# A change to a kernel

A Trainium2 kernel in raw Bass. Each change is traced through the code before it is run; then its result is given, and at the end why.

## The inputs

From the reference program:

~~~python
kernel_name = 'mk_seq_postln_d2_jaxref_r8_6058c7'
~~~

The reference program's inputs, by name, type and shape:

~~~text
L0_attn_resid: float32 [2, 2048, 128]
L0_attn_norm_w: float32 [128]
L0_attn_skip_w: float32 [256, 128]
L0_attn_in_w: float32 [256, 128]
L0_attn_conv_w: float32 [256, 1, 4]
L0_attn_conv_b: float32 [256]
L0_attn_Wd1: float32 [64, 256]
L0_attn_Wd2_w: float32 [256, 64]
L0_attn_Wd2_b: float32 [256]
L0_attn_WB: float32 [16, 256]
L0_attn_WC: float32 [16, 256]
L0_attn_A_log: float32 [256, 16]
L0_attn_W_D: float32 [256]
L0_attn_out_w: float32 [128, 256]
L0_ffn_weight: float32 [128, 128]
L0_ffn_bias: float32 [128]
L0_ffn_delta_w: float32 [128, 4]
L0_ffn_delta_act: float32 [1]
L1_attn_ln_gamma: float32 [128]
L1_attn_ln_beta: float32 [128]
L1_attn_Wq: float32 [128, 1024]
L1_attn_Wk: float32 [128, 1024]
L1_attn_Wv: float32 [128, 1024]
L1_attn_Wo: float32 [1024, 128]
L1_ffn_router_w: float32 [128, 8]
L1_ffn_router_b: float32 [8]
L1_ffn_sw1: float32 [128, 256]
L1_ffn_sb1: float32 [256]
L1_ffn_sw2: float32 [256, 128]
L1_ffn_sb2: float32 [128]
L1_ffn_rw1: float32 [8, 128, 256]
L1_ffn_rb1: float32 [8, 256]
L1_ffn_rw2: float32 [8, 256, 128]
L1_ffn_rb2: float32 [8, 128]
~~~

## The kernel

This version passes the check below. Parts that the changes do not touch are left out, as marked.

~~~python
from contextlib import ExitStack
import numpy as np
import concourse.bass as bass
from concourse import mybir
F32 = mybir.dt.float32
F32R = mybir.dt.float32r
BF16 = mybir.dt.bfloat16
U32 = mybir.dt.uint32
ALU = mybir.AluOpType
ACT = mybir.ActivationFunctionType
X_AXIS = mybir.AxisListType.X
P = 128
BANK = 512
BATCH, SEQ, D = 2, 2048, 128
TILES = SEQ // P
CHUNKS = SEQ // BANK
TPC = BANK // P
E, N, DDELTA, TAPS = 256, 16, 64, 4
EH = E // P
SCAN = 1024
SCANS = SEQ // SCAN
SLOTS = 2
# ... lines 23 to 27 left out
EXPERTS, HID = 8, 256
HH = HID // P
# ... lines 30 to 33 left out
def spread(ap, *dims):
    out = ap
    for _ in dims:
        out = out.unsqueeze(len(out.shape))
    return out.to_broadcast(list(ap.shape) + list(dims))
# ... lines 39 to 55 stand in the diff
    def __init__(self, engine, sem):
        self.engine, self.sem, self.n = engine, sem, 0
    def mark(self, ins):
        self.n += 1
        ins.then_inc(self.sem, 1)
    def wait(self):
        self.engine.wait_ge(self.sem, self.n)
# ... lines 63 to 94 left out
def square_act(nc, act, x, tmp, centred, squared, turn):
    act.wait_ge(centred, turn)
    nc.scalar.activation(tmp, x, ACT.Square).then_inc(squared, 1)
# ... lines 98 to 105 left out
def fp4_quantise(nc, st, x, blocks, amax, pow2, scale, gain, xs, pw, q, width=QBLOCK, scaled=None):
# ... lines 107 to 121 left out
def build(nc, ins, out):
    x_mid = [nc.dram_tensor(f"x_mid_{i}", (BATCH, SEQ, D), F32, kind="Internal").ap() for i in range(2)]
    with Phase(nc) as ph:
        ident = ph.sbuf("ident", [P, P])
        ident_bf = ph.sbuf("ident_bf", [P, P], BF16)
# ... lines 127 to 133 stand in the diff
                nc.gpsimd.memset(ones[:], 1.0).then_inc(made, 1)
                nc.gpsimd.memset(ident[:], 0.0).then_inc(made, 1)
                nc.gpsimd.memset(exponent[:], -0.5).then_inc(made, 1)
                pool.wait_ge(made, 3)
                nc.gpsimd.affine_select(out=ident[:], in_=ident[:], compare_op=ALU.not_equal, fill=1.0,
                                        base=0, pattern=[[-1, P]], channel_multiplier=1).then_inc(made, 1)
            @block.vector
            def _(dve):
                dve.wait_ge(made, 4)
                nc.vector.tensor_copy(ident_bf[:], ident[:]).then_inc(copied, 1)
# ... lines 144 to 151 stand in the diff
    return x[bass.ds(b, 1), c * BANK:(c + 1) * BANK, :].rearrange("a (t p) d -> p (a t) d", p=P)
def phase1(nc, ins, x_out, ident, ident_bf, ones, exponent, psum):
    with Phase(nc) as ph:
# ... lines 155 to 181 left out
        with Phase(nc) as su, nc.Block() as block:
# ... lines 183 to 185 left out
            step, w_quantised, w_turned = (su.sem(s) for s in ("step", "w_quantised", "w_turned"))
            loads = [
# ... lines 188 to 203 left out
            def _(sp):
                for dst, src in loads[0::2]:
                    sp.dma_start(dst, src).then_inc(weights, 16)
            @block.gpsimd
            def _(pool):
                nc.gpsimd.memset(pick_f[:], 0.0).then_inc(memset, 1)
                pool.wait_ge(memset, 1)
                for r in range(2):
                    nc.gpsimd.affine_select(out=pick_f[:], in_=pick_f[:], compare_op=ALU.not_equal, fill=1.0,
                                            base=-2 * N * r, pattern=[[-1, 2 * N], [0, P]],
                                            channel_multiplier=1).then_inc(picked, 1)
                    pool.wait_ge(picked, r + 1)
            @block.scalar
            def _(act):
                for dst, src in loads[1::2]:
                    act.dma_start(dst, src).then_inc(weights, 16)
                act.wait_ge(weights, 16 * len(loads))
                st = Steps(act, act_done)
                st.link(nc.scalar.activation(decay[:], decay[:], ACT.Exp))
                for d, g in ((delta_w, gain_w), (delta_act, gain_act)):
                    st.link(nc.scalar.activation(g[:], d[:], ACT.Tanh, scale=4.0))
                    st.link(nc.scalar.activation(g[:], g[:], ACT.Exp, scale=0.5 * LN2))
                act.wait_ge(picked, 2)
                st.link(nc.scalar.copy(pick[:], pick_f[:]))
# ... lines 228 to 249 left out
            def _(pe):
                pe.wait_ge(w_quantised, 1)
                nc.tensor.transpose(psum[:, 0:D], qw[:, 0, :], ident[:]).then_inc(w_turned, 1)
        nc.all_engine_barrier(sems_to_clear=sem_range(su.sems))
        resid = ph.sbuf("resid", [P, TILES, D])
        work = ph.sbuf("work", [P, TILES, D])
# ... lines 256 to 262 left out
        bc_rows = nc.dram_tensor("bc_rows", (2 * N, SEQ), F32, kind="Internal").ap()
# ... lines 264 to 267 left out
def mixer_inputs(nc, ph, ins, b, m):
    resid, work, xnT, xcT, gate, delta, dx, bc = (m[k] for k in "resid work xnT xcT gate delta dx bc".split())
    in_wT, taps, tap_wT, skip_wT, bcd_wT, d2_wT = (m[k] for k in "in_wT taps tap_wT skip_wT bcd_wT d2_wT".split())
    conv_b, d2_b, norm_w, stat, psum, ident, bc_rows = (m[k] for k in "conv_b d2_b norm_w stat psum ident bc_rows".split())
    PIECE = 2 * BANK
# ... lines 273 to 275 left out
    with Phase(nc) as su, nc.Block() as block:
# ... lines 277 to 279 left out
        loaded, step, var_ready, rstd_rough, normed, turned, xn_ready = (
# ... lines 281 to 289 left out
        def _(sp):
            for c in range(CHUNKS):
                sp.dma_start(resid[:, c * TPC:(c + 1) * TPC, :], tokens(ins["resid"], b, c)).then_inc(loaded, 16)
            sp.wait_ge(rows_done, CHUNKS)
            sp.dma_start(bc_rows, rows[:]).then_inc(rows_stored, 16)
            sp.wait_ge(rows_stored, 16)
        @block.gpsimd
        def _(pool):
            nc.gpsimd.memset(xnT[:, 0:TAPS - 1], 0.0).then_inc(xn_ready, 1)
# ... lines 299 to 427 left out
    nc.all_engine_barrier(sems_to_clear=sem_range(su.sems))
def by_pool(i, h):
    return h == 1 and i % 2 == 1
def mixer_scan(nc, m):
    xcT, gate, delta, dx, bc, carry, decay, w_d, pick, psum, ident, bc_rows, work, xnT = (
        m[k] for k in "xcT gate delta dx bc carry decay w_d pick psum ident bc_rows work xnT".split())
# ... lines 434 to 436 left out
    with Phase(nc) as su:
# ... lines 438 to 450 left out
        items = [(s, n) for s in range(SCANS) for n in range(N)]
# ... lines 452 to 454 left out
        with nc.Block() as block:
            @block.sync
            def _(sp):
                for i in range(len(items)):
                    if by_pool(i, 1):
                        k = pooled(i)
                        if k >= SLOTS:
                            sp.wait_ge(fed_by_pool, k - SLOTS + 1)
                        sp.dma_start(b_sb[:, k % SLOTS, :], row(i, 0)).then_inc(b_loaded[k % SLOTS], 16)
                    if i >= C_SLOTS:
                        sp.wait_ge(seen_ready, i - C_SLOTS + 1)
                    sp.dma_start(c_sb[:, i % C_SLOTS, :], row(i, 1)).then_inc(c_loaded[i % C_SLOTS], 16)
# ... lines 467 to 500 left out
            def _(act):
                for i, (s, n) in enumerate(items):
                    cols = slice(s * SCAN, (s + 1) * SCAN)
                    for h in range(EH):
# ... lines 505 to 511 left out
                        nc.scalar.activation(dst, delta[:, h, cols], ACT.Exp,
                                             scale=decay[:, h, n:n + 1]).then_inc(a_ready[h], 1)
# ... lines 514 to 520 left out
            def _(dve):
# ... lines 522 to 546 left out
                def finish(s):
                    cols = slice(s * SCAN, (s + 1) * SCAN)
# ... lines 549 to 592 left out
        nc.all_engine_barrier(sems_to_clear=sem_range(su.sems))
def mixer_output(nc, x_out, b, m):
    resid, work, dx, out_wT, stat, gain_act, ffn_parts, ffn_bias, psum, ident_bf, six, two = (
        m[k] for k in "resid work dx out_wT stat gain_act ffn_parts ffn_bias psum ident_bf six two".split())
    with Phase(nc) as su:
# ... lines 598 to 602 left out
        projected, step, act_step, var_ready, rstd_rough, factors, normed, normed_act = (
            su.sem(s) for s in "projected step act_step var_ready rstd_rough factors normed normed_act".split())
        quantised, turned, turned_sb, multiplied, stored, scaled, biased = (
# ... lines 606 to 608 left out
        with nc.Block() as block:
# ... lines 610 to 629 left out
            def _(dve):
                st = Steps(dve, step)
                flat = lambda ap: ap.rearrange("p t d -> p (t d)")
                for c in range(CHUNKS):
                    dve.wait_ge(projected, TPC * (c + 1))
                    cols = slice(c * BANK, (c + 1) * BANK)
# ... lines 636 to 651 left out
                for c in range(CHUNKS):
                    dve.wait_ge(multiplied, TPC * (c + 1))
                    cols = slice(c * BANK, (c + 1) * BANK)
# ... lines 655 to 658 left out
            def _(pool):
                pool.wait_ge(scaled, 1)
                nc.gpsimd.tensor_tensor(resid[:], resid[:], ffn_bias[:].unsqueeze(1).to_broadcast([P, TILES, D]),
                                        ALU.add).then_inc(biased, 1)
            @block.sync
            def _(sp):
                for c in range(CHUNKS):
                    sp.wait_ge(normed, HALF + (c + 1) * TPC // 2)
                    sp.wait_ge(normed_act, HALF + (c + 1) * TPC // 2)
                    sp.dma_start(tokens(x_out, b, c), resid[:, c * TPC:(c + 1) * TPC, :]).then_inc(stored, 16)
                sp.wait_ge(stored, 16 * CHUNKS)
            @block.scalar
            def _(act):
                nc.scalar.preload_act_table_set(EXP_LN)
                st = Steps(act, act_step)
# ... lines 674 to 680 stand in the diff
        stat = ph.sbuf("stat2", [P, 4, TILES])
        six = ph.sbuf("six2", [P, TILES, 6])
        two = ph.sbuf("two2", [P, TILES, 2])
# ... lines 684 to 686 left out
        w_o = ph.sbuf("w_o", [P, 2, D])
# ... lines 688 to 693 left out
        row_ones = ph.sbuf("row_ones", [P, P], F32R)
        quarters = ph.sbuf("quarters", [P, 2, 2, PAIR_MAXES])
        o_raw = ph.sbuf("o_raw", [P, BANK])
# ... lines 697 to 712 stand in the diff
                    st.link(nc.vector.memset(zero_one[:, 0:1], 0.0))
                    st.link(nc.vector.memset(zero_one[:, 1:2], 1.0))
                    for i in range(2):
                        nc.vector.tensor_copy(row_shift[:, i, :], zero_one[:, 0:1].to_broadcast([P, BANK])).then_inc(filled, 1)
                    nc.vector.tensor_copy(row_ones[:], zero_one[:, 0:1].to_broadcast([P, P])).then_inc(filled, 1)
                    dve.wait_ge(filled, 3)
                    for h in range(2):
                        nc.vector.tensor_copy(row_ones[64 * h:64 * h + 2, :],
# ... lines 721 to 735 stand in the diff
        with nc.Block() as block:
            @block.sync
            def _(sp):
                for c in range(CHUNKS):
                    sp.dma_start(xa[:, c * TPC:(c + 1) * TPC, :], tokens(x_in, b, c)).then_inc(loaded, 16)
                for pair in range(2):
                    for i, w in enumerate(("Wq", "Wk", "Wv")):
                        sp.dma_start(w_qkv[:, pair, i, :], ins[w][:, pair * P:(pair + 1) * P]).then_inc(weights, 16)
                    sp.dma_start(w_o[:, pair, :], ins["Wo"][pair * P:(pair + 1) * P, :]).then_inc(weights, 16)
                sp.wait_ge(weights, 128)
            @block.vector
            def _(dve):
                st = Steps(dve, step)
                dve.wait_ge(loaded, 16 * CHUNKS)
                gather_dve(nc, st, xa, six, 0, TILES)
                layer_norm_dve(nc, dve, st, xa, TILES, six, two, stat, var_ready, rstd_rough, factors, 1, normed)
                for c in range(CHUNKS):
                    dve.wait_ge(turned, c + 1)
                    nc.vector.tensor_scalar(xaT[:, c * BANK:(c + 1) * BANK], banks(psum, c), gamma[:, 0:1], beta[:, 0:1],
                                            ALU.mult, ALU.add).then_inc(turned_sb, 1)
                dve.wait_ge(turned_sb, CHUNKS)
            @block.scalar
            def _(act):
                nc.scalar.preload_act_table_set(EXP_LN)
                layer_norm_act(nc, act, Steps(act, act_step), xa, TILES, stat, var_ready, rstd_rough, factors, 1, normed_act)
            @block.tensor
            def _(pe):
                for c in range(CHUNKS):
                    pe.wait_ge(normed, (c + 1) * TPC // 2)
                    pe.wait_ge(normed_act, (c + 1) * TPC // 2)
                    for j in range(TPC):
                        last = nc.tensor.transpose(psum[:, c * BANK + j * P:c * BANK + (j + 1) * P], xa[:, c * TPC + j, :], ident[:])
                    last.then_inc(turned, 1)
        nc.all_engine_barrier(sems_to_clear=sem_range(su.sems))
KT = TILES
LIVE = 8
PAIR_MAXES = TPC * CHUNKS
AHEAD = 6
# ... lines 774 to 785 left out
        last = nc.tensor.matmul(max_banks[:, piece(h)], q[hi(h), c * BANK + j * P:c * BANK + (j + 1) * P],
                                k[hi(h), piece(quarter)], start=True, stop=True)
# ... lines 788 to 802 left out
def project(nc, dst, w, xaT, i):
    c = i % CHUNKS
    if i < 2 * CHUNKS:
        return nc.tensor.matmul(dst, w[:, 1 - i // CHUNKS, :], xaT[:, piece(c)], start=True, stop=True)
    for j in range(TPC):
        last = nc.tensor.matmul(dst[:, j * P:(j + 1) * P], xaT[:, (c * TPC + j) * P:(c * TPC + j + 1) * P], w[:, 2, :],
                                start=True, stop=True)
    return last
# ... lines 811 to 820 stand in the diff
         shift_psum, shift_read) = (su.sem(s) for s in (
            "step proj_psum rounded raw_ready rest_done_v rest_done_g v_read max_psum max_read shift_ready "
            "shift_psum shift_read").split())
        BY_V = CHUNKS
        steps = [(0, n) for n in range(PAIR_MAXES)] + [(1, n) for n in range(AHEAD)]
        AFTER = {2 * j + 1: j + CHUNKS + 1 for j in range(2 * CHUNKS - 1)}
        max_banks = lambda s: banks(psum, 4 + 2 * (s % 2), 2)
# ... lines 828 to 833 stand in the diff
                    old = i - 4
                    if 0 <= old < BY_V:
# ... lines 836 to 841 left out
                for s, (c, n) in enumerate(steps):
# ... lines 843 to 852 left out
            def _(pool):
                for i in range(BY_V, 2 * CHUNKS):
                    pool.wait_ge(rounded, i + 1)
                    pool.wait_ge(raw_ready, i - BY_V + 1)
                    rest_part(nc.gpsimd, raw[:, i - BY_V, :], qm, qr, i).then_inc(rest_done_g, 1)
                pool.wait_ge(rest_done_g, 2 * CHUNKS - BY_V)
            @block.scalar
            def _(act):
# ... lines 861 to 871 left out
                for h in range(2):
                    at = 64 * h
                    nc.scalar.copy(row_shift[at:at + 2, 0, :], psum[at:at + 2, 0:BANK]).then_inc(shift_read, 1)
# ... lines 875 to 878 left out
            def _(dve):
# ... lines 880 to 884 left out
                for s, (c, n) in enumerate(steps):
                    dve.wait_ge(max_psum, s + 1)
                    read_max(nc, quarters[:, c % 2], max_banks(s), n).then_inc(max_read, 1)
                    if s == PAIR_MAXES - 1:
                        dve.wait_ge(max_read, PAIR_MAXES)
# ... lines 890 to 896 stand in the diff
    o_raw, den_g, rec = (m[k] for k in "o_raw den_g rec".split())
    GC = PAIRS * CHUNKS
    units = [(g, kt) for g in range(GC) for kt in range(KT)]
    uses = []
    for u, (g, kt) in enumerate(units):
# ... lines 902 to 908 left out
        elif what is not None and g + CHUNKS < GC:
            uses.append((what, g, u))
    at_unit = {u: k for k, (what, g, u) in enumerate(uses)}
# ... lines 912 to 918 stand in the diff
        (weights, out_weight, step, max_psum, max_read, shift_ready, shift_read, s_psum, p_ready, pv_done, added_g,
         o_copied, rec_rough, rec_step, rec_ready, o_ready, rounded, bank7_full, bank7_free) = (
            su.sem(s) for s in (
                "weights out_weight step max_psum max_read shift_ready shift_read s_psum p_ready pv_done added_g "
                "o_copied rec_rough rec_step rec_ready o_ready rounded bank7_full bank7_free").split())
# ... lines 924 to 930 left out
        with nc.Block() as block:
            @block.sync
            def _(sp):
                for pair in range(PAIRS - 2):
                    to, cols = pair % 2, slice((pair + 2) * P, (pair + 3) * P)
                    if pair:
                        sp.wait_ge(bank7_full, use_of[2, CHUNKS * pair - 1] + 1)
                    for i, w in enumerate(("Wq", "Wk", "Wv")):
                        sp.dma_start(w_qkv[:, to, i, :], ins[w][:, cols]).then_inc(weights, 16)
                    sp.wait_ge(weights, 48 * (pair + 1))
                    sp.wait_ge(bank7_full, use_of["out", CHUNKS * pair + CHUNKS - 1] + 1)
                    sp.dma_start(w_o[:, to, :], ins["Wo"][cols, :]).then_inc(out_weight, 16)
                    sp.wait_ge(out_weight, 16 * (pair + 1))
            @block.tensor
            def _(pe):
# ... lines 946 to 954 left out
                def scores(u):
# ... lines 956 to 961 left out
                    keys, cols = slice(kt * P, (kt + 1) * P), piece(g % CHUNKS)
                    terms = [(km[:, keys], qm[:, cols]), (km[:, keys], qr[:, cols]), (kr[:, keys], qm[:, cols]),
# ... lines 964 to 1062 left out
            def _(pool):
                n = 0
                for u, (g, kt) in enumerate(units):
# ... lines 1066 to 1068 left out
                    src = flat(p[:, u % LIVE])
                    pool.wait_ge(p_ready, u + 1)
                    if kt == 1:
                        if g >= 2:
                            pool.wait_ge(bank7_full, use_of["den", g - 2] + 1)
                        first = flat(p[:, (u - 1) % LIVE])
                    else:
                        pool.wait_ge(added_g, n)
                        first = sums
# ... lines 1078 to 1081 left out
            def _(dve):
# ... lines 1083 to 1100 left out
                def add_outputs(k):
                    what, g, _ = uses[k]
                    cols = piece(g % CHUNKS)
# ... lines 1104 to 1128 left out
                        normalise(uses[at_unit[u - 4]][1])
                dve.wait_ge(bank7_free, len(uses))
        nc.all_engine_barrier(sems_to_clear=sem_range(su.sems))
# ... lines 1132 to 1138 stand in the diff
        den_psum, rec_rough, o_ready, out_psum, added = (
            su.sem(s) for s in "den_psum rec_rough o_ready out_psum added".split())
        den_bank, out_bank = banks(psum, 6), banks(psum, 7)
        with nc.Block() as block:
            @block.sync
            def _(sp):
                for c in range(CHUNKS):
                    sp.dma_start(x_tok[:, c * TPC:(c + 1) * TPC, :], tokens(x_in, b, c)).then_inc(loaded, 16)
                for c in range(CHUNKS):
                    sp.wait_ge(normed, (c + 1) * TPC // 2)
                    sp.wait_ge(normed_act, (c + 1) * TPC // 2)
                    sp.dma_start(tokens(x_out, b, c), x_tok[:, c * TPC:(c + 1) * TPC, :]).then_inc(stored, 16)
                sp.wait_ge(stored, 16 * CHUNKS)
# ... lines 1152 to 1166 left out
            def _(dve):
# ... lines 1168 to 1176 left out
                dve.wait_ge(loaded, 16 * CHUNKS)
                for c in range(CHUNKS):
                    dve.wait_ge(turned, c + 1)
                    cols = slice(c * BANK, (c + 1) * BANK)
# ... lines 1181 to 1184 left out
            def _(act):
                nc.scalar.preload_act_table_set(EXP_LN)
                st = Steps(act, act_step)
                act.wait_ge(den_psum, 1)
                st.link(nc.scalar.activation(rec[:], den_bank, ACT.Ln))
# ... lines 1190 to 1240 stand in the diff
        probs = ph.sbuf("probs", [P, TPC, EXPERTS])
# ... lines 1242 to 1257 stand in the diff
            turn_bank, small_bank = banks(psum, 6), banks(psum, 7)
            with nc.Block() as block:
# ... lines 1260 to 1278 stand in the diff
                    def turn_x(u):
# ... lines 1280 to 1285 stand in the diff
                    def route(u):
                        pe.wait_ge(turned_sb, u + 1)
                        if u:
                            pe.wait_ge(biased, u)
                        for j in range(TPC):
                            last = nc.tensor.matmul(small_bank[:, j * EXPERTS:(j + 1) * EXPERTS], xT[:, u % 2, j * P:(j + 1) * P],
                                                    router_w[:], start=True, stop=True)
                        last.then_inc(logits, 1)
                    def up(k):
# ... lines 1295 to 1303 stand in the diff
                        pe.wait_ge(hid_ready, HH * (k + 1))
                        if k >= 2:
# ... lines 1306 to 1311 stand in the diff
                                nc.tensor.matmul(dst, weightT[:, u % 2, j * P:(j + 1) * P], down_b[:], start=True, stop=False)
                            for h in range(HH):
                                last = nc.tensor.matmul(dst, hid[:, k % 2, h, j * P:(j + 1) * P], down_w[:, e, h, :],
# ... lines 1315 to 1320 stand in the diff
                        if k + 1 < len(steps):
# ... lines 1322 to 1333 stand in the diff
                def _(act):
                    def copy_x(u):
# ... lines 1336 to 1347 stand in the diff
                            act.wait_ge(down_psum, k - 1)
                        for h in range(HH):
                            nc.scalar.activation(hid[:, k % 2, h, :], up_bank(k)[:, h * BANK:(h + 1) * BANK], ACT.Gelu,
                                                 bias=up_b[:, e, h:h + 1]).then_inc(hid_ready, 1)
                        if e == 1 and u:
                            square_act(nc, act, mixed[:, (u - 1) % 2], work[:], centred, squared, u)
                        if e == W_TURN_AT + 1:
# ... lines 1355 to 1366 stand in the diff
                    wide = lambda ap: ap.unsqueeze(2).to_broadcast([P, TPC, EXPERTS])
                    mean, ss, y, t = (stat[:, i, 0:TPC] for i in range(4))
                    def bias(u):
                        dve.wait_ge(logits, u + 1)
                        st.link(nc.vector.tensor_tensor(probs[:], small_bank[:, 0:TPC * EXPERTS].rearrange("p (t e) -> p t e", e=EXPERTS),
                                                        router_b[:].unsqueeze(1).to_broadcast([P, TPC, EXPERTS]), ALU.add))
                        st.link(nc.vector.reduce_max(col[:, 0, :], probs[:], X_AXIS))
                        nc.vector.tensor_tensor(probs[:], probs[:], wide(col[:, 0, :]), ALU.subtract).then_inc(biased, 1)
                    def choose(u):
                        dve.wait_ge(exped, u + 1)
# ... lines 1377 to 1389 left out
                        if u >= 2:
                            dve.wait_ge(w_turned, u - 1)
                        nc.vector.tensor_tensor(weight[:, u % 2, :, 0:EXPERTS], mask[:], probs[:], ALU.mult).then_inc(weighted, 1)
                        dve.wait_ge(weighted, u + 1)
                    def centre(u):
                        m = mixed[:, u % 2]
                        st.link(nc.vector.reduce_sum(mean, m, X_AXIS))
                        st.link(nc.vector.tensor_scalar(mean, mean, 1.0 / D, None, ALU.mult))
                        nc.vector.tensor_tensor(m, m, spread(mean, D), ALU.subtract).then_inc(centred, 1)
                    def variance(u):
                        dve.wait_ge(squared, u + 1)
                        st.link(nc.vector.reduce_sum(ss, work[:], X_AXIS))
                        nc.vector.tensor_scalar(ss, ss, 1.0 / D, EPS, ALU.mult, ALU.add).then_inc(var_ready, 1)
                    def scale(u):
# ... lines 1404 to 1413 stand in the diff
                        if e < ALL - 1:
                            share = EXPERTS * u + e
                            if share >= 2:
                                dve.wait_ge(summed, share - 1)
                            nc.vector.tensor_tensor(part[:, e % 2], src, spread(weight[:, u % 2, :, e], D), ALU.mult).then_inc(down_read, 1)
                        else:
                            dve.wait_ge(summed, EXPERTS * (u + 1))
                            nc.vector.tensor_tensor(mixed[:, u % 2], mixed[:, u % 2], src, ALU.add).then_inc(down_read, 1)
                            dve.wait_ge(down_read, k + 1)
                            centre(u)
                        if u and e == 0:
# ... lines 1425 to 1441 stand in the diff
                        for e in range(EXPERTS):
                            pool.wait_ge(down_read, ALL * u + e + 1)
                            if e:
                                pool.wait_ge(summed, EXPERTS * u + e)
                            nc.gpsimd.tensor_tensor(mixed[:, u % 2], x[:, u % 2] if e == 0 else mixed[:, u % 2],
# ... lines 1447 to 1453 stand in the diff
        return np.ascontiguousarray(a)
    i = {k: np.asarray(v) for k, v in inputs.items()}
    return {
# ... lines 1457 to 1477 left out
    ins = {name[3:]: nc.dram_tensor(name, a.shape, mybir.dt.from_np(a.dtype), kind="ExternalInput").ap()
           for name, a in arrays.items()}
# ... lines 1480 to 1482 left out
~~~

## The check

Each version is built for the chip and then run in the instruction-level simulator with its race detector on. The run must end, and the outputs must be finite and agree with the reference within bounds. A version can fail by a data race, a semaphore race, a deadlock, NaN or inf, wrong values, a read of memory that it has not written, or a refusal by the build. The simulator fills memory that was never written with NaN and refuses most reads of bytes that still belong to an earlier tile. The race detector takes semaphore waits and drains, with what follows from them, as order. Queue order serves between TensorE's matmuls and transposes, except in the row-tile case below; on another engine it does not order a compute instruction's write after an earlier compute instruction's read, whatever the distance. It also counts as data races, when nothing orders them, two engines on one PSUM bank and 32-partition quadrant, reads included; two matmuls from different row tiles of one tiling mode into one bank and quadrant; and two Pool instructions in which different Q7 cores both read or both write the same 16 partitions, the cores being counted from each operand's start partition. A wait on an engine's compute instruction covers its earlier compute instructions. Most reads of SBUF or PSUM bytes last written under another tensor's name are refused, padding included.

## Change 1, to the kernel above

~~~diff
--- before.py
+++ after.py
@@ -39,17 +39,17 @@
 def sem_range(sems):
     return range(min(s.num for s in sems), max(s.num for s in sems) + 1)
 class Phase:
-    def __init__(self, nc):
-        self.nc, self.ctx, self.sems = nc, ExitStack(), []
+    def __init__(self, nc, tag=""):
+        self.nc, self.tag, self.ctx, self.sems = nc, tag, ExitStack(), []
     def __enter__(self):
         self.ctx.__enter__()
         return self
     def __exit__(self, *a):
         return self.ctx.__exit__(*a)
     def sbuf(self, name, shape, dt=F32):
-        return self.ctx.enter_context(self.nc.sbuf_tensor(name, shape, dt))
+        return self.ctx.enter_context(self.nc.sbuf_tensor(name + self.tag, shape, dt))
     def sem(self, name):
-        s = self.ctx.enter_context(self.nc.semaphore(name))
+        s = self.ctx.enter_context(self.nc.semaphore(name + self.tag))
         self.sems.append(s)
         return s
 class Steps:
@@ -127,7 +127,7 @@
         ones = ph.sbuf("ones", [P, P])
         exponent = ph.sbuf("exponent", [P, TPC])
         psum = ph.ctx.enter_context(nc.psum_tensor("psum", [P, 8 * BANK], F32))
-        made, copied = ph.sem("made"), ph.sem("copied")
+        made, copied, experts_loaded = ph.sem("made"), ph.sem("copied"), ph.sem("experts_loaded")
         with nc.Block() as block:
             @block.gpsimd
             def _(pool):
@@ -144,8 +144,10 @@
                 dve.wait_ge(copied, 1)
         shared = dict(ident=ident, ident_bf=ident_bf, ones=ones, exponent=exponent, psum=psum)
         phase1(nc, ins, x_mid[0], **shared)
-        phase2(nc, ins, x_mid[0], x_mid[1], **shared)
-        phase3(nc, ins, x_mid[1], out, **shared)
+        with Phase(nc) as late:
+            experts = expert_weights(late, ins, experts_loaded)
+            phase2(nc, ins, x_mid[0], x_mid[1], experts, **shared)
+            phase3(nc, ins, x_mid[1], out, experts, **shared)
 def banks(psum, first, count=1, parts=P):
     return psum[0:parts, first * BANK:(first + count) * BANK]
 def tokens(x, b, c):
@@ -674,7 +676,7 @@
                 for turn in (1, 2):
                     layer_norm_act(nc, act, st, resid, TILES, stat, *norm, turn, normed_act)
         nc.all_engine_barrier(sems_to_clear=sem_range(su.sems))
-def phase2(nc, ins, x_in, x_out, ident, ident_bf, ones, exponent, psum):
+def phase2(nc, ins, x_in, x_out, experts, ident, ident_bf, ones, exponent, psum):
     with Phase(nc) as ph:
         xaT = ph.sbuf("xaT", [P, SEQ])
         attnT = ph.sbuf("attnT", [P, SEQ])
@@ -697,16 +699,20 @@
         den_g = ph.sbuf("den_g", [P, 2, 2, BANK])
         rec = ph.sbuf("rec", [P, BANK])
         newt = ph.sbuf("newt", [P, BANK])
-        common = {k: x for k, x in locals().items() if k not in ("nc", "x_in", "x_out", "ins", "ph")}
+        common = {k: x for k, x in locals().items() if k not in ("nc", "x_in", "x_out", "ins", "ph", "experts")}
         with Phase(nc) as su:
             zero_one = su.sbuf("zero_one", [P, 2])
-            loaded, filled, constants, step = (su.sem(s) for s in ("loaded", "filled", "constants", "step"))
+            loaded, filled, cleared, step = (su.sem(s) for s in ("loaded", "filled", "cleared", "step"))
             with nc.Block() as block:
                 @block.sync
                 def _(sp):
                     sp.dma_start(gamma[:], ins["ln_gamma"]).then_inc(loaded, 16)
                     sp.dma_start(beta[:], ins["ln_beta"]).then_inc(loaded, 16)
                     sp.wait_ge(loaded, 32)
+                @block.gpsimd
+                def _(pool):
+                    nc.gpsimd.memset(experts["down_b"][:], 0.0).then_inc(cleared, 1)
+                    pool.wait_ge(cleared, 1)
                 @block.vector
                 def _(dve):
                     st = Steps(dve, step)
@@ -721,15 +727,15 @@
                                               zero_one[64 * h:64 * h + 2, 1:2].to_broadcast([2, P])).then_inc(filled, 1)
                     dve.wait_ge(filled, 5)
             nc.all_engine_barrier(sems_to_clear=sem_range(su.sems))
-        with nc.Fori(0, BATCH) as b:
+        for b in range(BATCH):
             attention_input(nc, ins, x_in, b, common)
-            attention_first(nc, common)
-            attention_pairs(nc, ins, common)
+            attention_first(nc, b, common, experts if b == 0 else None)
+            attention_pairs(nc, ins, b, common)
             attention_output(nc, x_in, x_out, b, common)
 def attention_input(nc, ins, x_in, b, m):
     xaT, attnT, stat, six, two, gamma, beta, psum, ident, w_qkv, w_o = (
         m[k] for k in "xaT attnT stat six two gamma beta psum ident w_qkv w_o".split())
-    with Phase(nc) as su:
+    with Phase(nc, f"_{b}") as su:
         xa = su.sbuf("xa", [P, TILES, D])
         loaded, step, act_step, var_ready, rstd_rough, factors, normed, normed_act, turned, turned_sb, weights = (
             su.sem(s) for s in "loaded step act_step var_ready rstd_rough factors normed normed_act turned turned_sb weights".split())
@@ -811,10 +817,10 @@
 def rest_part(engine, src, main, rest, i):
     c = piece(i % CHUNKS)
     return engine.tensor_tensor(rest[:, c], src, main[:, c].bitcast(F32), ALU.subtract)
-def attention_first(nc, m):
+def attention_first(nc, b, m, experts):
     xaT, w_qkv, w_o, v, k_main, k_rest, q_main, q_rest, row_shift, quarters, ident_bf, psum = (
         m[k] for k in "xaT w_qkv w_o v k_main k_rest q_main q_rest row_shift quarters ident_bf psum".split())
-    with Phase(nc) as su:
+    with Phase(nc, f"_{b}") as su:
         maxima = su.sbuf("maxima0", [P, 2 * TPC])
         shift = su.sbuf("shift0", [P, 2 * TPC, 2], BF16)
         (step, proj_psum, rounded, raw_ready, rest_done_v, rest_done_g, v_read, max_psum, max_read, shift_ready,
@@ -828,6 +834,11 @@
         raw = su.sbuf("raw", [P, 2 * CHUNKS - BY_V, BANK])
         km, kr, qm, qr = (t[:, 0] for t in (k_main, k_rest, q_main, q_rest))
         with nc.Block() as block:
+            if experts is not None:
+                @block.sync
+                def _(sp):
+                    for dst, src in experts["loads"]:
+                        sp.dma_start(dst, src).then_inc(experts["loaded"], 16)
             @block.tensor
             def _(pe):
                 def projection(i):
@@ -890,7 +901,7 @@
                         make_shift(nc, st, quarters[:, 0], maxima[:], shift).then_inc(shift_ready, 1)
                 dve.wait_ge(max_read, len(steps))
         nc.all_engine_barrier(sems_to_clear=sem_range(su.sems))
-def attention_pairs(nc, ins, m):
+def attention_pairs(nc, ins, b, m):
     xaT, attnT, w_qkv, w_o, v, k_main, k_rest, q_main, q_rest, ones, ident_bf, psum = (
         m[k] for k in "xaT attnT w_qkv w_o v k_main k_rest q_main q_rest ones ident_bf psum".split())
     row_shift, row_ones, quarters = (m[k] for k in "row_shift row_ones quarters".split())
@@ -912,7 +923,7 @@
     use_of = {(what, g): k for k, (what, g, u) in enumerate(uses)}
     max_units = [u for u, (g, kt) in enumerate(units) if max_step(g, kt)[0] < GC]
     adds = KT - 1
-    with Phase(nc) as su:
+    with Phase(nc, f"_{b}") as su:
         p = su.sbuf("p", [P, LIVE, 2, BANK])
         maxima = su.sbuf("maxima", [P, 2 * TPC])
         shift = su.sbuf("shift", [P, 2 * TPC, 2], BF16)
@@ -1132,7 +1143,7 @@
 def attention_output(nc, x_in, x_out, b, m):
     attnT, stat, six, two, psum, ident = (m[k] for k in "attnT stat six two psum ident".split())
     o_raw, den_g, rec, newt, w_o, ones = (m[k] for k in "o_raw den_g rec newt w_o ones".split())
-    with Phase(nc) as su:
+    with Phase(nc, f"_{b}") as su:
         x_tok = su.sbuf("x_tok", [P, TILES, D])
         loaded, step, act_step, var_ready, rstd_rough, factors, normed, normed_act, turned, stored = (
             su.sem(s) for s in "loaded step act_step var_ready rstd_rough factors normed normed_act turned stored".split())
@@ -1190,51 +1201,39 @@
                 nc.scalar.activation(rec[:], rec[:], ACT.Exp, scale=-1.0).then_inc(rec_rough, 1)
                 layer_norm_act(nc, act, st, x_tok, TILES, stat, var_ready, rstd_rough, factors, 1, normed_act)
         nc.all_engine_barrier(sems_to_clear=sem_range(su.sems))
-def phase3(nc, ins, x_in, out, ident, ident_bf, ones, exponent, psum):
-    ALL = EXPERTS + 1
+ALL = EXPERTS + 1
+GROUPS = BATCH * CHUNKS
+def expert_weights(ph, ins, loaded):
+    up_w = ph.sbuf("up_w", [P, ALL, HID])
+    down_w = ph.sbuf("down_w", [P, ALL, HH, D])
+    up_b = ph.sbuf("up_b", [P, ALL, HH])
+    down_b = ph.sbuf("down_b", [P, D])
+    router_w = ph.sbuf("router_w", [P, EXPERTS])
+    router_b = ph.sbuf("router_b", [P, EXPERTS])
+    loads = [
+        (up_w[:, 0:EXPERTS, :], ins["rw1"].rearrange("e d h -> d e h")),
+        (up_w[:, EXPERTS, :], ins["sw1"]),
+        (down_w[:, EXPERTS], ins["sw2"].rearrange("(k p) d -> p k d", p=P)),
+        (up_b[:, 0:EXPERTS, :], ins["rb1"].rearrange("p (e k) -> p e k", e=EXPERTS)),
+        (up_b[:, EXPERTS, :], ins["sb1"]),
+        (down_b[0:EXPERTS, :], ins["rb2"]), (down_b[EXPERTS:ALL, :], ins["sb2"]),
+        (router_w[:], ins["router_w"]),
+        (router_b[:], ins["router_b"].unsqueeze(0).to_broadcast([P, EXPERTS])),
+    ] + [(down_w[:, e], ins["rw2"][e, :, :].rearrange("(k p) d -> p k d", p=P)) for e in range(EXPERTS)]
+    return locals()
+def phase3(nc, ins, x_in, out, experts, ident, ident_bf, ones, exponent, psum):
+    up_w, down_w, up_b, down_b, router_w, router_b, loads, weights_loaded = (
+        experts[k] for k in "up_w down_w up_b down_b router_w router_b loads loaded".split())
     with Phase(nc) as ph:
-        up_w = ph.sbuf("up_w", [P, ALL, HID])
-        down_w = ph.sbuf("down_w", [P, ALL, HH, D])
-        up_b = ph.sbuf("up_b", [P, ALL, HH])
-        down_b = ph.sbuf("down_b", [ALL, D])
-        router_w = ph.sbuf("router_w", [P, EXPERTS])
-        router_b = ph.sbuf("router_b", [P, EXPERTS])
         order = ph.sbuf("order", [P, EXPERTS])
+        order_i = ph.sbuf("order_i", [P, EXPERTS], mybir.dt.int32)
+        up_main = ph.sbuf("up_main", [P, ALL, HID], F32R)
+        up_rest = ph.sbuf("up_rest", [P, ALL, HID], F32R)
         stat = ph.sbuf("stat3", [P, 4, TILES])
-        with Phase(nc) as su:
-            loaded, made = su.sem("loaded"), su.sem("order_made")
-            order_i = su.sbuf("order_i", [P, EXPERTS], mybir.dt.int32)
-            loads = [
-                (up_w[:, 0:EXPERTS, :], ins["rw1"].rearrange("e d h -> d e h")),
-                (up_w[:, EXPERTS, :], ins["sw1"]),
-                (down_w[:, EXPERTS], ins["sw2"].rearrange("(k p) d -> p k d", p=P)),
-                (up_b[:, 0:EXPERTS, :], ins["rb1"].rearrange("p (e k) -> p e k", e=EXPERTS)),
-                (up_b[:, EXPERTS, :], ins["sb1"]),
-                (down_b[0:EXPERTS, :], ins["rb2"]), (down_b[EXPERTS:ALL, :], ins["sb2"]),
-                (router_w[:], ins["router_w"]),
-                (router_b[:], ins["router_b"].unsqueeze(0).to_broadcast([P, EXPERTS])),
-            ] + [(down_w[:, e], ins["rw2"][e, :, :].rearrange("(k p) d -> p k d", p=P)) for e in range(EXPERTS)]
-            with nc.Block() as block:
-                @block.sync
-                def _(sp):
-                    for dst, src in loads[0::2]:
-                        sp.dma_start(dst, src).then_inc(loaded, 16)
-                    sp.wait_ge(loaded, 16 * len(loads))
-                @block.scalar
-                def _(act):
-                    for dst, src in loads[1::2]:
-                        act.dma_start(dst, src).then_inc(loaded, 16)
-                @block.gpsimd
-                def _(pool):
-                    nc.gpsimd.iota(order_i[:], [[1, EXPERTS]], base=-EXPERTS, channel_multiplier=0).then_inc(made, 1)
-                @block.vector
-                def _(dve):
-                    dve.wait_ge(made, 1)
-                    nc.vector.tensor_copy(order[:], order_i[:]).then_inc(made, 1)
-                    dve.wait_ge(made, 2)
-            nc.all_engine_barrier(sems_to_clear=sem_range(su.sems))
         x = ph.sbuf("x3", [P, 2, TPC, D])
         xT = ph.sbuf("x3T", [P, 2, BANK])
+        x_main = ph.sbuf("x3_main", [P, 2, BANK], F32R)
+        x_rest = ph.sbuf("x3_rest", [P, 2, BANK], F32R)
         mixed = ph.sbuf("mixed", [P, 2, TPC, D])
         part = ph.sbuf("part", [P, 2, TPC, D])
         work = ph.sbuf("work3", [P, TPC, D])
@@ -1242,16 +1241,16 @@
         left = ph.sbuf("left", [P, TPC, EXPERTS])
         mask = ph.sbuf("mask", [P, TPC, EXPERTS])
         weight = ph.sbuf("weight", [P, 2, TPC, ALL])
-        weightT = ph.sbuf("weightT", [ALL, 2, BANK])
+        weightT = ph.sbuf("weightT", [P, 2, BANK])
         col = ph.sbuf("col", [P, 2, TPC])
         hid = ph.sbuf("hid", [P, 2, HH, BANK])
         W_TURN_AT, X_TURN_AT, ROUTE_AT, SHARE_AT = 2, 3, 5, 7
-        steps = [(u, e) for u in range(CHUNKS) for e in range(ALL)]
-        with nc.Fori(0, BATCH) as b, Phase(nc) as su:
-            (loaded, step, turned, turned_sb, logits, biased, exped, weighted, w_turned, w_turned_sb,
+        steps = [(u, e) for u in range(GROUPS) for e in range(ALL)]
+        with Phase(nc) as su:
+            (loaded, order_made, cleared, step, turned, turned_sb, split, x_split, main_ready, rest_ready, logits, biased, exped, weighted, w_turned, w_turned_sb,
              up_psum, hid_ready, down_psum, down_read, summed, centred, squared, var_ready, rstd_rough, normed, stored) = (
                 su.sem(s) for s in (
-                    "loaded step turned turned_sb logits biased exped weighted w_turned w_turned_sb up_psum "
+                    "loaded order_made cleared step turned turned_sb split x_split main_ready rest_ready logits biased exped weighted w_turned w_turned_sb up_psum "
                     "hid_ready down_psum down_read summed centred squared var_ready rstd_rough normed stored").split())
             up_bank = lambda k: banks(psum, 2 * (k % 2), 2)
             down_bank = lambda k: banks(psum, 4 + k % 2)
@@ -1260,19 +1259,19 @@
                 @block.sync
                 def _(sp):
                     def load(u):
-                        sp.dma_start(x[:, u % 2], tokens(x_in, b, u)).then_inc(loaded, 16)
+                        sp.dma_start(x[:, u % 2], tokens(x_in, u // CHUNKS, u % CHUNKS)).then_inc(loaded, 16)
                     load(0)
                     sp.wait_ge(loaded, 16)
                     load(1)
-                    for u in range(CHUNKS):
-                        if u + 2 < CHUNKS:
+                    for u in range(GROUPS):
+                        if u + 2 < GROUPS:
                             sp.wait_ge(summed, EXPERTS * u + 1)
                             sp.wait_ge(turned, u + 1)
                             sp.wait_ge(loaded, 16 * (u + 2))
                             load(u + 2)
                         sp.wait_ge(normed, u + 1)
-                        sp.dma_start(tokens(out, b, u), mixed[:, u % 2]).then_inc(stored, 16)
-                        if u + 2 < CHUNKS or u == CHUNKS - 1:
+                        sp.dma_start(tokens(out, u // CHUNKS, u % CHUNKS), mixed[:, u % 2]).then_inc(stored, 16)
+                        if u + 2 < GROUPS or u == GROUPS - 1:
                             sp.wait_ge(stored, 16 * (u + 1))
                 @block.tensor
                 def _(pe):
@@ -1280,6 +1279,7 @@
                         pe.wait_ge(loaded, 16 * (u + 1))
                         if u:
                             pe.wait_ge(w_turned_sb, u)
+                            pe.wait_ge(x_split, u)
                         for j in range(TPC):
                             last = nc.tensor.transpose(turn_bank[:, j * P:(j + 1) * P], x[:, u % 2, j, :], ident[:])
                         last.then_inc(turned, 1)
@@ -1295,9 +1295,18 @@
                         u, e = steps[k]
                         if k >= 2:
                             pe.wait_ge(hid_ready, HH * (k - 1))
+                        if u == 0:
+                            pe.wait_ge(main_ready, e + 1)
+                            pe.wait_ge(rest_ready, e + 1)
+                        if e == 0:
+                            pe.wait_ge(split, u + 1)
+                            pe.wait_ge(x_split, u + 1)
                         for h in range(HH):
-                            last = nc.tensor.matmul(up_bank(k)[:, h * BANK:(h + 1) * BANK], up_w[:, e, h * P:(h + 1) * P],
-                                                    xT[:, u % 2], start=True, stop=True)
+                            cols = slice(h * P, (h + 1) * P)
+                            terms = ((up_main, x_main), (up_main, x_rest), (up_rest, x_main))
+                            for i, (left, right) in enumerate(terms):
+                                last = nc.tensor.matmul(up_bank(k)[:, h * BANK:(h + 1) * BANK], left[:, e, cols], right[:, u % 2],
+                                                        start=(i == 0), stop=(i == len(terms) - 1))
                         last.then_inc(up_psum, 1)
                     def down(k):
                         u, e = steps[k]
@@ -1306,6 +1315,7 @@
                             pe.wait_ge(down_read, k - 1)
                         if e == ALL - 1:
                             pe.wait_ge(w_turned_sb, u + 1)
+                            pe.wait_ge(cleared, 1)
                         for j in range(TPC):
                             dst = down_bank(k)[:, j * P:(j + 1) * P]
                             if e == ALL - 1:
@@ -1315,6 +1325,7 @@
                                                         start=(h == 0 and e < ALL - 1), stop=(h == HH - 1))
                         last.then_inc(down_psum, 1)
                     turn_x(0)
+                    pe.wait_ge(weights_loaded, 16 * len(loads))
                     route(0)
                     up(0)
                     for k, (u, e) in enumerate(steps):
@@ -1322,12 +1333,13 @@
                             up(k + 1)
                         if e == W_TURN_AT:
                             pe.wait_ge(weighted, u + 1)
+                            pe.wait_ge(x_split, u + 1)
                             for j in range(TPC):
                                 last = nc.tensor.transpose(turn_bank[0:ALL, j * P:(j + 1) * P], weight[:, u % 2, j, :], ident[:])
                             last.then_inc(w_turned, 1)
-                        if e == X_TURN_AT and u + 1 < CHUNKS:
+                        if e == X_TURN_AT and u + 1 < GROUPS:
                             turn_x(u + 1)
-                        if e == ROUTE_AT and u + 1 < CHUNKS:
+                        if e == ROUTE_AT and u + 1 < GROUPS:
                             route(u + 1)
                         down(k)
                 @block.scalar
@@ -1336,12 +1348,18 @@
                         act.wait_ge(turned, u + 1)
                         if u >= 2:
                             act.wait_ge(up_psum, ALL * (u - 1))
+                        nc.scalar.copy(x_main[:, u % 2], turn_bank).then_inc(split, 1)
                         nc.scalar.copy(xT[:, u % 2], turn_bank).then_inc(turned_sb, 1)
                     def share(u):
                         act.wait_ge(biased, u + 1)
                         nc.scalar.activation(probs[:], probs[:], ACT.Exp).then_inc(exped, 1)
+                    act.wait_ge(weights_loaded, 16 * len(loads))
+                    for e in range(3):
+                        nc.scalar.copy(up_main[:, e, :], up_w[:, e, :]).then_inc(main_ready, 1)
                     copy_x(0)
                     share(0)
+                    for e in range(3, ALL):
+                        nc.scalar.copy(up_main[:, e, :], up_w[:, e, :]).then_inc(main_ready, 1)
                     for k, (u, e) in enumerate(steps):
                         act.wait_ge(up_psum, k + 1)
                         if k >= 2:
@@ -1355,12 +1373,13 @@
                             act.wait_ge(w_turned, u + 1)
                             if u >= 2:
                                 act.wait_ge(down_psum, ALL * (u - 1))
-                            nc.scalar.copy(weightT[:, u % 2], turn_bank[0:ALL, :]).then_inc(w_turned_sb, 1)
-                        if e == X_TURN_AT + 1 and u + 1 < CHUNKS:
+                            act.wait_ge(cleared, 1)
+                            nc.scalar.copy(weightT[0:ALL, u % 2], turn_bank[0:ALL, :]).then_inc(w_turned_sb, 1)
+                        if e == X_TURN_AT + 1 and u + 1 < GROUPS:
                             copy_x(u + 1)
-                        if e == SHARE_AT and u + 1 < CHUNKS:
+                        if e == SHARE_AT and u + 1 < GROUPS:
                             share(u + 1)
-                    square_act(nc, act, mixed[:, (CHUNKS - 1) % 2], work[:], centred, squared, CHUNKS)
+                    square_act(nc, act, mixed[:, (GROUPS - 1) % 2], work[:], centred, squared, GROUPS)
                 @block.vector
                 def _(dve):
                     st = Steps(dve, step)
@@ -1404,10 +1423,27 @@
                         dve.wait_ge(rstd_rough, u + 1)
                         newton(nc, st, y, ss, t)
                         nc.vector.tensor_tensor(mixed[:, u % 2], mixed[:, u % 2], spread(y, D), ALU.mult).then_inc(normed, 1)
+                    def rest_of_x(u):
+                        dve.wait_ge(split, u + 1)
+                        if u >= 2:
+                            dve.wait_ge(up_psum, ALL * (u - 1))
+                        nc.vector.tensor_tensor(x_rest[:, u % 2], turn_bank, x_main[:, u % 2].bitcast(F32),
+                                                ALU.subtract).then_inc(x_split, 1)
+                    def rest_of_weights(first, last):
+                        for e in range(first, last):
+                            dve.wait_ge(main_ready, e + 1)
+                            nc.vector.tensor_tensor(up_rest[:, e, :], up_w[:, e, :], up_main[:, e, :].bitcast(F32),
+                                                    ALU.subtract).then_inc(rest_ready, 1)
+                    dve.wait_ge(order_made, 2)
+                    nc.vector.tensor_copy(order[:], order_i[:]).then_inc(order_made, 1)
                     for u in range(2):
                         st.link(nc.vector.memset(weight[:, u, :, EXPERTS:ALL], 1.0))
+                    dve.wait_ge(order_made, 3)
+                    rest_of_weights(0, 3)
+                    rest_of_x(0)
                     bias(0)
                     choose(0)
+                    rest_of_weights(3, ALL)
                     for k, (u, e) in enumerate(steps):
                         dve.wait_ge(down_psum, k + 1)
                         src = down_bank(k).rearrange("p (t d) -> p t d", d=D)
@@ -1425,17 +1461,21 @@
                             variance(u - 1)
                         if u and e == 1:
                             scale(u - 1)
-                        if e == ROUTE_AT and u + 1 < CHUNKS:
+                        if e == X_TURN_AT + 1 and u + 1 < GROUPS:
+                            rest_of_x(u + 1)
+                        if e == ROUTE_AT and u + 1 < GROUPS:
                             bias(u + 1)
-                        if e == SHARE_AT and u + 1 < CHUNKS:
+                        if e == SHARE_AT and u + 1 < GROUPS:
                             choose(u + 1)
-                    variance(CHUNKS - 1)
-                    scale(CHUNKS - 1)
+                    variance(GROUPS - 1)
+                    scale(GROUPS - 1)
                 @block.gpsimd
                 def _(pool):
                     def power(u):
                         inverse_root_pool(nc, pool, stat, TPC, exponent, var_ready, rstd_rough, u + 1)
-                    for u in range(CHUNKS):
+                    nc.gpsimd.iota(order_i[:], [[1, EXPERTS]], base=-EXPERTS, channel_multiplier=0).then_inc(order_made, 2)
+                    nc.gpsimd.memset(weightT[:], 0.0).then_inc(cleared, 1)
+                    for u in range(GROUPS):
                         pool.wait_ge(loaded, 16 * (u + 1))
                         if u >= 2:
                             pool.wait_ge(stored, 16 * (u - 1))
@@ -1447,7 +1487,7 @@
                                                     part[:, e % 2], ALU.add).then_inc(summed, 1)
                             if e == 0 and u:
                                 power(u - 1)
-                    power(CHUNKS - 1)
+                    power(GROUPS - 1)
             nc.all_engine_barrier(sems_to_clear=sem_range(su.sems))
 def lay_out(**inputs):
     def c(a):
~~~

### Trace

1. Hunks in order.
   - `Phase` gains `tag`, appended to SBUF and semaphore names.
   - `build` adds semaphore `experts_loaded` and phase `late`, which holds the expert weights across phases 2 and 3.
   - `phase2` takes `experts`, keeps it out of `common`, and renames `constants` to `cleared`. Pool memsets `down_b`. `Fori` becomes a Python loop with tags.
   - `attention_first` at b = 0 issues the 17 weight DMAs on sync.
   - `expert_weights` allocates `up_w`, `down_w`, `up_b`, `down_b` (now [P, D]), `router_w` and `router_b`.
   - `phase3` drops its setup block; adds `up_main`, `up_rest`, `x3_main`, `x3_rest` in F32R; widens `weightT` to P; and runs 8 groups, u = 0..7, with no `Fori`.
   - PE: three matmul terms per `up`; waits on `split`, `x_split`, `main_ready`, `rest_ready`, `cleared`, `weights_loaded`.
   - ACT: `copy_x` reads `turn_bank` (PSUM bank 6) twice; also copies `up_main`.
   - DVE: `rest_of_x` reads bank 6; also `rest_of_weights` and the `order` copy.
   - Pool: iota into `order_i`, memset of `weightT`.

2. Names. The loop `for b in range(BATCH)` unrolls, so tags "_0" and "_1" separate the two copies. `tokens` takes an integer through `bass.ds(b, 1)`. `common` omits `experts`, and `experts["loaded"]` is the `loaded` parameter in the returned `locals()`. `experts_loaded` belongs to the outermost phase and is taken before any `su` semaphore, so it should lie below the ranges cleared at each barrier. Nothing wrong shows.

3. Does the expert data arrive in order? The memset of `down_b` increments `cleared`, Pool waits 1, and the all-engine barrier follows. Only then does `attention_first` write rows 0..7 and 8 by DMA. Seventeen loads give 9 + 8 = 17 × 16 = 272. PE and ACT wait on `16 * len(loads)` = 272. DVE reads `up_w` after `main_ready`, which ACT raises after its own wait, and reads `router_b` after `logits`, which PE raises after its wait. Rows 9..127 of `down_b` are zero. The removed waits on the old `loaded` are thus replaced.

4. Space. `up_w` is 9 × 256 × 4 = 9216 bytes and `down_w` the same, now resident during phase 2. Phase 2's own total cannot be formed, since lines 684 to 686 and 688 to 693 are left out. In phase 3 `up_main` and `up_rest` add 18432 bytes and `x3_main`/`x3_rest` 8192, beside tiles that are mostly 2 to 8 KiB each, far from the limit.

5. `order_i` and `order`. Pool's iota carries `.then_inc(order_made, 2)`; DVE waits 2, copies and raises 3, then waits 3. The value 2 can come only from iota, so no other increment meets that wait. Is an increment of 2 on a compute instruction legal? The Trainium skill's overview says compute semaphores increment by 1, which leaves a small risk of a refusal; whether the builder enforces it is not shown.

6. `weightT`. Pool memsets all of it and raises `cleared`. ACT waits `cleared` 1 before writing `weightT[0:ALL]`, and PE waits it before the 128-row matmul with `down_b[:]`. Rows 9..127 contribute 0 × 0. Closed by those two waits.

7. The `up` terms. At k = 0, h = 0 writes bank 0 with `start` on the first of three terms, and h = 1 writes bank 1. Each bank holds one accumulation group. Operands are F32R, written as F32R by ACT `copy` and DVE `tensor_tensor`. The loop's `left` is local to `up`, so `choose` still sees the tile. At u = 0, `main_ready` and `rest_ready` reach e + 1; at e = 0, `split` and `x_split` reach u + 1.

8. Start-up without deadlock? ACT: mains 0..2, `copy_x(0)`, then `share(0)` on `biased` 1. DVE: rests 0..2, `rest_of_x(0)` on `split` 1, `bias(0)` on `logits` 1. PE: `turn_x(0)`, the weight wait, `route(0)` on `turned_sb` 1. So `biased` comes, then `exped`, then `choose(0)`, and both engines do items 3..8. `up(0)` needs only item 0. No cycle appears.

9. Bank 6 during `copy_x(0)`. PE's transposes end at `turned` 1. ACT then issues
   `nc.scalar.copy(x_main[:, u % 2], turn_bank).then_inc(split, 1)` and, next,
   `nc.scalar.copy(xT[:, u % 2], turn_bank).then_inc(turned_sb, 1)`.
   DVE issues `dve.wait_ge(split, u + 1)` followed by `nc.vector.tensor_tensor(x_rest[:, u % 2], turn_bank, x_main[:, u % 2].bitcast(F32), ...)`. Is DVE's read of bank 6 ordered against ACT's second read? `split` = 1 covers the first copy only. `turned_sb` is raised by the second copy, and DVE does not wait on it before `rest_of_x(0)`. Its earlier waits are `order_made` 2 and 3, its own `step`, and `main_ready` 1..3, all satisfied before the second copy is issued.
   In the other direction, ACT's second copy has no wait at all between it and the first, so it does not follow `x_split` either. Both reads cover all 128 partitions of bank 6 and are free to run as soon as the first copy ends.

10. Does reading on both sides matter? The Trainium skill's PSUM page states that ScalarE read with VectorE read on one bank and quadrant raises `PSUM_COLLISION`, and the check counts two engines on one bank and quadrant with reads included. The operand pairing itself is legal: one PSUM input and one SBUF input.

11. A middle trip, u = 3 with `copy_x(4)` at e = 4, k = 31. ACT passes `up_psum` 32, later `turned` 5 and `up_psum` 27, then issues both copies back to back. DVE passes `down_psum` 32, then `split` 5 and `up_psum` 27, and reads bank 6. `turned_sb` 5 is again missing from DVE's waits; its `logits` 5 wait in `bias(4)` comes only at e = 5. The last such trip, u = 6 for group 7, repeats this. No trip has an ordering chain.

12. The other uses of bank 6. PE's weight transposes at e = 2 wait `x_split` u + 1, and ACT's xT copy is already covered by `route(u)`, which waited `turned_sb` u + 1. `turn_x(u + 1)` waits `w_turned_sb` u + 1 and `x_split` u + 1. PE against either reader is therefore ordered; only ACT against DVE is open.

13. Slot reuse. `x_main` and `x_rest` at u = 2 wait `up_psum` 9, which says that group 0's nine `up` calls are finished. Loads of `x` wait `summed` and `turned`. These close.

14. Weighing. The unordered pair in step 9 occurs on every schedule at the first group: ACT's `xT` copy and DVE's `x_rest` subtraction both on bank 6. The increment of 2 in step 5 and phase 2's unseen space total are lesser possibilities of refusal. The forecast is a data race reported as a PSUM bank conflict between ScalarE and VectorE in phase 3.

Verdict before the run: it fails with a data race (chance of passing: 4 in 100).

### Result

The version failed with a data race.

~~~text
PsumBankConflict: PSUM bank conflict (core 0): DVE READ(psum) and the earlier Activation READ(psum) both use PSUM bank 6, partitions 0-31, and nothing orders them: the earlier instruction is Activation instruction #1841 and engine DVE is only synchronized with Activation instructions through #1840.
Prior Instruction I-33383 : ACT TensorCopy out=[dt.float32@x3T_set:[[1024, 128], [1, 512]]] in=[dt.float32@psum_set+3072:[[4096, 128], [1, 512]]]  update:S[turned_sb]++1
Current Instruction I-33781 : DVE TensorTensor wait:S[split]>=1 out=[dt.float32r@x3_rest_set:[[1024, 128], [1, 512]]] in=[dt.float32@psum_set+3072:[[4096, 128], [1, 512]], dt.float32@x3_main_set:[[1024, 128], [1, 512]]] op=AluOpType.subtract  update:S[x_split]++1
~~~

## Trying a fix

Step 9 found it: ACT's `turned_sb` copy of bank 6 is the unordered reader #1841, and DVE's `split` wait covers Activation only through #1840. The repair puts the subtraction after that second copy; waiting on `turned_sb` also covers the first copy.

~~~diff
--- before.py
+++ after.py
@@ -1425,5 +1425,5 @@
                         nc.vector.tensor_tensor(mixed[:, u % 2], mixed[:, u % 2], spread(y, D), ALU.mult).then_inc(normed, 1)
                     def rest_of_x(u):
-                        dve.wait_ge(split, u + 1)
+                        dve.wait_ge(turned_sb, u + 1)
                         if u >= 2:
                             dve.wait_ge(up_psum, ALL * (u - 1))
~~~

Both ACT reads of `turn_bank` now end before `rest_of_x` reads it, in all eight groups. The later transposes already wait on `x_split`, which orders ACT's next read after DVE's. ACT waits for nothing between its two copies, so no deadlock arises, and later `turned_sb` increments follow the counted ones on ACT. The risk left is a second fault that the first one hid, in lines left out or in the numbers. Chance of passing: 88 in 100.

The patched version passed the check.

The pass confirms that the `turned_sb` wait orders both ACT copies of `turn_bank` before the subtraction; the patched version was not run on a chip. This cures the fault. It gives up only the overlap of DVE's read with ACT's second copy, which was the fault, and keeps the whole change. Making the `xT` copy wait for `x_split` u + 1 instead would also order the pair, but no run tested it.

## Why change 1 failed

The deciding rule is that two engines may not use one PSUM bank and quadrant unordered, reads included; the check and the Trainium skill's PSUM page both state it. Before the change only ScalarE read `turn_bank`, so its copy had no second reader to be ordered against.

On a chip. The PSUM page reports ScalarE-read with VectorE-read on one bank and quadrant raising `PSUM_COLLISION`, with readers mostly getting wrong data when they overlap. This kernel on a chip: not run.

The trace in hindsight. The forecast was right. Steps 9 and 10 decided it, and their conclusions hold. One clause of step 9 is false: the waits on `order_made` and on DVE's own `step` count Pool and DVE instructions, so nothing makes them satisfied before ACT issues the second copy. What counts is that none of DVE's waits rests on that copy. Step 5's doubt about an increment of 2 on iota is settled for the build: the patched version keeps it and passes. The space doubt of steps 4 and 14 is settled likewise, since the patch changes no allocation; it rested on left-out lines. Step 11's later trips are not named in the message, which stops at the first group, but follow from the same lines.

To carry over. When a second engine is added as a reader of a PSUM bank, check that each access the first engine makes to the same bank and quadrant is ordered before or after the new read, not only the access that produces its other operand.
